# A change to a kernel

A Trainium2 kernel in raw Bass. Each change is traced through the code before it is run; then its result is given, and at the end why.

## The inputs

The reference program's inputs, by name, type and shape:

~~~text
x: float32 [4, 512, 512]
ctx_1024: float32 [4, 512, 256]
L0_attn_w_q: float32 [512, 512]
L0_attn_w_k: float32 [512, 512]
L0_attn_w_v: float32 [512, 512]
L0_attn_w_o: float32 [512, 512]
L0_xattn_in_proj_w: float32 [512, 256]
L0_xattn_conv_w: float32 [512, 4]
L0_xattn_conv_b: float32 [512]
L0_xattn_x_proj_w: float32 [48, 512]
L0_xattn_dt_proj_w: float32 [512, 16]
L0_xattn_dt_proj_b: float32 [512]
L0_xattn_A_log: float32 [512, 16]
L0_xattn_D: float32 [512]
L0_ffn_router_w: float32 [8, 512]
L0_ffn_w_gate: float32 [8, 352, 512]
L0_ffn_w_up: float32 [8, 352, 512]
L0_ffn_w_down: float32 [8, 512, 352]
~~~

## The kernel

This version passes the check below. Parts that the changes do not touch are left out, as marked.

~~~python
from contextlib import ExitStack
import concourse.bass as bass
from concourse import mybir
P = 128
NB, S, E = 4, 512, 512
KT = E // P
TOK = NB * S
TT = TOK // P
TB = S // P
HD, HG = 32, 4
NG = 4
NST = 16
DCX, KC = 256, 2
DC = 4
DR = 16
NBC = 2 * NST
XR = 3 * NBC + DR
TURNS = NB * NG
NE, FI = 8, 352
FK = 3
FL = FI - 2 * P
TILES = (2 * TOK) // P + NE
EPS = 1e-5
ROUND = 1.5 * 2.0**23
KB = 1024
FRONT_DVE, JOIN_DVE = 37, 29
ALU = mybir.AluOpType
ACT = mybir.ActivationFunctionType
AX = mybir.AxisListType.X
# ... lines 30 to 32 left out
U32 = mybir.dt.uint32
MAX_STEP = [[m for m in range(16) if 2 + m // 4 == n] for n in range(NST)]
AT_STEP = [[i for i in range(16) if 7 + i * 9 // 16 == n] for n in range(NST)]
HEAD_STEP = [9, 11, 13, NST]
NDA, NBS, NH, NHC, NPT = 4, 3, 3, 3, 3
class Chain:
    def __init__(self, eng, sem):
        self.eng, self.sem, self.done, self.at, self.n, self.per = eng, sem, 0, 0, 0, None
    def turn(self, i, per):
        self.at, self.n, self.per = i * per + self.done, 0, per
    def ended(self, turns):
        assert self.n == self.per, (self.n, self.per)
        self.done, self.n, self.per = self.done + turns * self.per, 0, None
        self.at = self.done
    def mark(self, ins):
        ins.then_inc(self.sem, 1)
        self.n += 1
        if self.per is None:
            self.done, self.at, self.n = self.done + 1, self.done + 1, 0
        return self.at + self.n
    def link(self, ins):
        self.eng.wait_ge(self.sem, self.mark(ins))
def apart(eng, steps):
    eng.sem_inc(steps, 1)
def decoder_layer(nc, x, ctx_t, w_attn_t, in_w_t, ssm_par, xp_t, dt_w_t, router_t, wg_t, wu_t, wd_t,
                  k_square, k_sel, k_shift, k_route, out):
    x_tok = x.rearrange("b (t p) c -> b p t c", p=P)
    with ExitStack() as ctx:
        base = (nc.sbuf_base + 63) // 64 * 64
        def at(name, offset, shape, dt):
            return nc.alloc_sbuf_tensor_at(name, shape, dt, offset=base + int(offset))
        def psum(name, shape, dt):
            return ctx.enter_context(nc.psum_tensor(name, shape, dt))
        def sem(name):
            return ctx.enter_context(nc.semaphore(name))
        o = 0
        def take(name, shape, dt, size):
            nonlocal o
            t = at(name, o, shape, dt)
            o += size
            return t
        delta = take("delta", [P, 2, S], F32, 4 * KB)
        du = take("du", [P, 2, S], F32, 4 * KB)
        dA = take("dA", [P, NDA, S], F32, NDA * 2 * KB)
        dBu = take("dBu", [P, NDA, S], F32, NDA * 2 * KB)
        Bs = take("Bs", [P, NBS, S], F32, NBS * 2 * KB)
        hC = take("hC", [P, NHC, S], F32, NHC * 2 * KB)
        qf = take("qf", [P, S], F32, 2 * KB)
        kf = take("kf", [P, S], F32, 2 * KB)
        vf = take("vf", [P, TB, HG, HD + 1], F32, 2112)
        pT = take("pT", [P, NPT, S], F32, NPT * 2 * KB)
        sp_ab = take("sp_ab", [P, S], F32, 2 * KB)
        sp_ex = take("sp_ex", [P, S], F32, 2 * KB)
        sp_u1 = take("sp_u1", [P, S], F32, 2 * KB)
        sp_ln = take("sp_ln", [P, S], F32, 2 * KB)
        sp_r = take("sp_r", [P, S], F32, 2 * KB)
        sp_one = take("sp_one", [P, 1], F32, 32)
        dt_wc = take("dt_wc", [XR, P], F32, 512)
        mT = take("mT", [P, S], BF16, KB)
        xqT = take("xqT", [P, KT, TOK], BF16, 16 * KB)
        scale_row = take("scale_row", [P, TOK], F32, 8 * KB)
        assert o <= 88 * KB, o
        f_junk = at("f_junk", 0, [P, KT, E], F32)
        f_xc = at("f_xc", 8 * KB, [P, TB, E], F32)
        f_xm = at("f_xm", 16 * KB, [P, TB, E], F32)
# ... lines 98 to 105 left out
        bcs = at("bcs", 120 * KB, [3 * NBC, TOK], BF16)
        dt_w = at("dt_w", 124 * KB, [XR, E], F32)
        in_w = at("in_w", 126 * KB, [P, KC, E], F32)
        h = at("h", 126 * KB, [P, NH, S], F32)
        xp_w = at("xp_w", 130 * KB, [P, NG, XR], F32)
        Du = at("Du", 134 * KB, [P, S], F32)
        zeros = at("zeros", 132 * KB, [P, E], F32)
        j_z = at("j_z", 120 * KB, [P, TB, E], F32)
        j_x = at("j_x", 128 * KB, [P, TB, E], F32)
        wT = at("wT", 136 * KB, [P, 4, KT, E], BF16)
# ... lines 116 to 121 left out
        identF = take("identF", [P, P], F32, 512)
# ... lines 123 to 125 left out
        triB = take("triB", [P, P], BF16, 256)
        onesF = take("onesF", [P, P], F32, 512)
        onesB = take("onesB", [P, P], BF16, 256)
        sel = take("sel", [3 * NBC, NBC, P], BF16, 8 * KB)
        shift = take("shift", [P, HG, P], BF16, KB)
        par = take("par", [P, NG, DC + 3 + NST], F32, 384)
        negA = take("negA", [P, NG, NST], F32, 256)
# ... lines 133 to 201 left out
        ps_misc, ps_sc, ps_o, ps_y, ps_C, ps_B = bank[0], bank[1:3], bank[3], bank[4], bank[5:7], bank[7]
        slots_x = nc.dram_tensor("slots_x", (TILES * P, E), F32, kind="Internal").ap()
        slots_y = nc.dram_tensor("slots_y", (TILES * P, E), F32, kind="Internal").ap()
        d_const, d_ssm, d_ctx = sem("d_const"), sem("d_ssm"), sem("d_ctx")
        d_w = [sem(f"d_w{i}") for i in range(4)]
        d_x = [sem(f"d_x{i}") for i in range(NB)]
        d_zero, d_route = sem("d_zero"), sem("d_route")
        consts, zeroed = sem("consts"), sem("zeroed")
        wabs_done, wsum_done, wt_done = sem("wabs_done"), sem("wsum_done"), sem("wt_done")
        negA_done = sem("negA_done")
        dve_steps, act_steps, pe_steps = sem("dve_steps"), sem("act_steps"), sem("pe_steps")
# ... lines 213 to 216 left out
            sem, ("f_in", "f_inev", "f_conv", "f_silu", "f_xd", "f_xdev", "f_split"))
        dt_ps, dt_abs, dt_exp, dt_u1, dt_ln, dt_relu, dt_done, du_done = map(
            sem, ("dt_ps", "dt_abs", "dt_exp", "dt_u1", "dt_ln", "dt_relu", "dt_done", "du_done"))
        dA_done, B_ps, B_ev, dBu_done, scan_done, C_ps, hC_done, y_acc, y_ps, y_ev, Du_done = map(
            sem, ("dA_done", "B_ps", "B_ev", "dBu_done", "scan_done", "C_ps", "hC_done", "y_acc",
                  "y_ps", "y_ev", "Du_done"))
        q_ps, q_ev, k_ps, k_ev, v_ps, v_ev, s_ps, max_done, mhl_done, mT_ps, mT_ev = map(
            sem, ("q_ps", "q_ev", "k_ps", "k_ev", "v_ps", "v_ev", "s_ps", "max_done", "mhl_done",
                  "mT_ps", "mT_ev"))
        st_ps, exp_done, pv_done, o_ev, dtw_ev = map(sem, ("st_ps", "exp_done", "pv_done", "o_ev", "dtw_ev"))
        main_done = sem("main_done")
        d_jx, j_used, j_quant, j_tr, j_trev, j_proj, j_x1, j_stats, j_rstd, j_silu, j_zt, j_gate, j_x2 = map(
            sem, ("d_jx", "j_used", "j_quant", "j_tr", "j_trev", "j_proj", "j_x1", "j_stats", "j_rstd",
                  "j_silu", "j_zt", "j_gate", "j_x2"))
        j_stats2, j_rstd2, j_nm2, j_norm, j_nt, j_ntev, j_lg, j_lgev = map(
            sem, ("j_stats2", "j_rstd2", "j_nm2", "j_norm", "j_nt", "j_ntev", "j_lg", "j_lgev"))
# ... lines 233 to 238 left out
        e_tr, e_trev, e_g, e_silu, e_act, e_at, e_atev, e_d, e_dev = map(
            sem, ("e_tr", "e_trev", "e_g", "e_silu", "e_act", "e_at", "e_atev", "e_d", "e_dev"))
# ... lines 241 to 246 left out
        def _(sp):
            for w in range(4):
                sp.dma_start(w_stage[:, w], w_attn_t[w].rearrange("(k p) o -> p k o", p=P)).then_inc(d_w[w], 16)
            sp.dma_start(c_sq[:], k_square.rearrange("k p c -> p k c")).then_inc(d_const, 16)
            sp.dma_start(c_sel[:], k_sel).then_inc(d_const, 16)
            sp.dma_start(c_shift[:], k_shift).then_inc(d_const, 16)
            sp.dma_start(par[:], ssm_par.rearrange("(g p) c -> p g c", p=P)).then_inc(d_ssm, 16)
            sp.dma_start(in_w[:], in_w_t.rearrange("(k p) o -> p k o", p=P)).then_inc(d_ssm, 16)
            sp.dma_start(dt_w[:], dt_w_t).then_inc(d_ssm, 16)
            sp.dma_start(xp_w[:], xp_t.rearrange("(g p) c -> p g c", p=P)).then_inc(d_ssm, 16)
            sp.dma_start(rw[:], router_t.rearrange("(k p) e -> p k e", p=P)).then_inc(d_const, 16)
            for b in range(NB):
                sp.dma_start(xa[:, b * TB:(b + 1) * TB], x_tok[b]).then_inc(d_x[b], 16)
            sp.dma_start(f_ctx[:], ctx_t.rearrange("b (k p) l -> p (b k) l", p=P).rearrange(
                "p (b k) l -> p b k l", k=KC)).then_inc(d_ctx, 16)
            sp.wait_ge(zeroed, 1)
            sp.dma_start(slots_x.rearrange("(t p) c -> p t c", p=P),
                         zeros[:, None, :].broadcast_to([P, TILES, E])).then_inc(d_zero, 16)
            sp.wait_ge(main_done, 4)
            with sp.Fori(0, NB) as b:
                sp.wait_ge(j_used, b + 1)
                sp.dma_start(j_x[:], x_tok[b]).then_inc(d_jx, 16)
            sp.dma_start(wg[:], wg_t.rearrange("e (k p) i -> p (e k) i", p=P).rearrange(
                "p (e k) i -> p e k i", k=KT)).then_inc(d_wg, 16)
            sp.dma_start(wu[:], wu_t.rearrange("e (k p) i -> p (e k) i", p=P).rearrange(
                "p (e k) i -> p e k i", k=KT)).then_inc(d_wu, 16)
            sp.wait_ge(j_lgev, NB + 1)
            sp.dma_start(c_route[:], k_route).then_inc(d_route, 16)
            for c in range(2):
                sp.dma_start(wd[:, :, c], wd_t[:, c * P:(c + 1) * P, :].rearrange("e p o -> p e o")).then_inc(d_wd, 16)
            sp.dma_start(wd[0:FL, :, 2], wd_t[:, 2 * P:FI, :].rearrange("e p o -> p e o")).then_inc(d_wd, 16)
            for c in range(4):
                sp.wait_ge(sc_done[c], 8 * TT)
            slots_xt = slots_x.rearrange("(t p) c -> t p c", p=P)
            with sp.Fori(0, TILES // 2) as i:
                for c in range(2):
                    sp.wait_ge(e_tr, i * 2 + c + 1)
                    sp.dma_start(e_x[:, c], slots_xt[i * 2 + c]).then_inc(d_ex[c], 16)
            for c in range(4):
                sp.wait_ge(d_out[c], 16 * (TT // 4))
        @block.gpsimd
        def _(pool):
            own = Chain(pool, pool_own)
            nc.gpsimd.memset(zeros[:], 0.0).then_inc(zeroed, 1)
            nc.gpsimd.memset(onesF[:], 1.0).then_inc(consts, 1)
            nc.gpsimd.memset(onesB[:], 1.0).then_inc(consts, 1)
            own.link(nc.gpsimd.memset(halfs[:], -0.5))
            pool.sem_inc(dBu_done, NBS)
            with pool.Fori(0, NB) as b:
                pool.wait_ge(f_stats, b + 1)
                nc.gpsimd.tensor_tensor(rstd[:], vare[:], halfs[:], ALU.pow).then_inc(f_rstd, 1)
            def softplus_end(nx, par_, i):
                pool.wait_ge(dt_u1, i)
                own.link(nc.gpsimd.tensor_tensor(sp_ab[:], sp_u1[:], sp_one[:, 0:1].broadcast_to([P, S]), ALU.subtract))
                own.link(nc.gpsimd.tensor_tensor(sp_ex[:], sp_ex[:], sp_ab[:], ALU.subtract))
                pool.wait_ge(dt_relu, i)
                own.link(nc.gpsimd.tensor_tensor(sp_ab[:], sp_ex[:], sp_r[:], ALU.add))
                pool.wait_ge(dt_ln, i)
                own.link(nc.gpsimd.tensor_tensor(delta[:, par_], sp_ab[:], sp_ln[:], ALU.add))
                pool.sem_inc(dt_done, 1)
                nc.gpsimd.tensor_tensor(du[:, par_], delta[:, par_], uy[:, nx], ALU.mult).then_inc(du_done, 1)
            pool.wait_ge(f_split, NB)
            own.link(nc.gpsimd.memset(sp_one[:], 1.0))
            softplus_end(0, 0, 1)
            with pool.Fori(0, TURNS // 2) as pair:
              own.turn(pair, 8)
              for c in range(2):
                it = pair * 2 + c
                pool.wait_ge(du_done, it + 1)
                for n in range(NST):
                    pool.wait_ge(B_ev, it * NST + n + 2)
                    pool.wait_ge(scan_done, it * NST + n + 1)
                    nc.gpsimd.tensor_tensor(dBu[:, n % NDA], du[:, c], Bs[:, n % NBS],
                                            ALU.mult).then_inc(dBu_done, 1)
                    if n == 10:
                        softplus_end((it + 1) % TURNS, 1 - c, it + 2)
            own.ended(TURNS // 2)
            pool.wait_ge(du_done, TURNS + 1)
            pool.sem_inc(main_done, 1)
            with pool.Fori(0, NB) as b:
                pool.wait_ge(j_stats, b + 1)
                nc.gpsimd.tensor_tensor(rstd[:], vare[:], halfs[:], ALU.pow).then_inc(j_rstd, 1)
                pool.wait_ge(j_stats2, b + 1)
                nc.gpsimd.tensor_tensor(rs2[:, bass.ts(b, TB)], vare[:], halfs[:], ALU.pow).then_inc(j_rstd2, 1)
            pool.wait_ge(r_slots, 1)
            pool.wait_ge(d_zero, 16)
            for t in range(TT):
                pool.wait_ge(r_norm, t + 1)
                for j in range(2):
                    pool.indirect_dma_start(
                        out=slots_x, out_offset=bass.IndirectOffsetOnAxis(ap=slot[:, j, t:t + 1], axis=0),
                        in_=j_n4[:, t % 4], in_offset=None).then_inc(sc_done[t % 4], 16)
            for c in range(2):
                pool.wait_ge(d_ey[c], 16 * (TILES // 2) + 16)
            for t in range(TT):
                if t >= 4:
                    pool.wait_ge(o_done, t - 3)
                for j in range(2):
                    pool.indirect_dma_start(
                        out=o_r[:, t % 4, j], out_offset=None, in_=slots_y,
                        in_offset=bass.IndirectOffsetOnAxis(ap=slot[:, j, t:t + 1], axis=0)).then_inc(g_row[t % 4], 16)
        @block.scalar
        def _(act):
# ... lines 350 to 361 left out
            with act.Fori(0, NB) as b:
# ... lines 363 to 376 left out
                for g in range(NG):
                    act.wait_ge(f_conv, b * NG + g + 1)
                    nc.scalar.activation(uy[:, b * NG + g], f_cv[:, g % 2], ACT.Silu).then_inc(f_silu, 1)
                act.wait_ge(f_xd, b + 1)
                nc.scalar.activation(xd[:, bass.ts(b, S)], bank[5][0:XR, :], ACT.Copy).then_inc(f_xdev, 1)
            dtb = DC + 1
            def softplus_mid(g, i):
                act.wait_ge(dt_relu, i)
                nc.scalar.activation(sp_ab[:], ps_misc[:], ACT.Abs, bias=par[:, g, dtb:dtb + 1]).then_inc(dt_abs, 1)
                act.wait_ge(dt_abs, i)
                nc.scalar.activation(sp_ex[:], sp_ab[:], ACT.Exp, scale=-1.0).then_inc(dt_exp, 1)
                act.wait_ge(dt_exp, i)
                nc.scalar.activation(sp_u1[:], sp_ex[:], ACT.Copy, bias=1.0).then_inc(dt_u1, 1)
                act.wait_ge(dt_u1, i)
                nc.scalar.activation(sp_ln[:], sp_u1[:], ACT.Ln).then_inc(dt_ln, 1)
            act.wait_ge(f_split, NB)
            softplus_mid(0, 1)
            act.wait_ge(vf_ones, 1)
            with act.Fori(0, TURNS) as it:
                b, g = it // NG, it % NG
                act.wait_ge(dt_done, it + 1)
                for n in range(NST):
                    act.wait_ge(scan_done, it * NST + n + 1)
                    nc.scalar.activation(dA[:, n % NDA], delta[:, it % 2], ACT.Exp,
                                         scale=negA[:, g, n:n + 1]).then_inc(dA_done, 1)
                    act.wait_ge(B_ps, it * NST + n + 1)
                    act.wait_ge(dBu_done, it * NST + n + 1)
                    nc.scalar.activation(Bs[:, n % NBS], ps_B[:], ACT.Copy).then_inc(B_ev, 1)
                    if n == 0:
                        act.wait_ge(y_ps, it + 1)
                        nc.scalar.activation(Du[:], uy[:, it], ACT.Identity,
                                             scale=par[:, g, DC + 2:DC + 3]).then_inc(Du_done, 1)
                    if n == 3:
                        act.wait_ge(v_ps, it + 1)
# ... lines 411 to 415 left out
                    if n == 5:
                        nc.scalar.activation(dt_wc[:], dt_w[:, bass.ds((it + 1) % NG * P, P)], ACT.Copy).then_inc(dtw_ev, 1)
                    if n == 7:
                        act.wait_ge(mT_ps, it + 1)
                        nc.scalar.activation(mT[0:2 * HG], ps_misc.bitcast(BF16)[0:2 * HG, 0:S], ACT.Copy).then_inc(mT_ev, 1)
                    if n == 9:
                        softplus_mid((it + 1) % NG, it + 2)
                    for i in AT_STEP[n]:
                        hh, kt = i // TB, i % TB
                        w = S - kt * P
                        act.wait_ge(st_ps, it * 16 + i + 1)
                        act.wait_ge(pv_done, it * 16 + i + 1)
                        nc.scalar.activation(pT[:, i % NPT, 0:w], ps_sc[i % 2][:, 0:w], ACT.Exp).then_inc(exp_done, 1)
                act.wait_ge(y_ps, it + 2)
                apart(act, act_steps)
                nc.scalar.activation(uy[:, it], ps_y[:], ACT.Copy).then_inc(y_ev, 1)
            act.wait_ge(y_ev, TURNS + 1)
            act.sem_inc(main_done, 1)
            with act.Fori(0, NB) as b:
# ... lines 435 to 445 left out
                def norm_back(t):
                    act.wait_ge(j_nt, b * TB + t + 3)
                    nc.scalar.activation(j_nT[:, t % 2], bank[5 + t % 2][:], ACT.Copy).then_inc(j_ntev, 1)
# ... lines 449 to 465 left out
            def transposed(j, c):
                act.wait_ge(e_tr, j + 3)
                act.wait_ge(e_g, j + 1)
                nc.scalar.activation(e_xT[:, c], bank[0][:], ACT.Copy).then_inc(e_trev, 1)
            def silu(j, c):
                act.wait_ge(e_g, j + 3)
                act.wait_ge(e_act, j + 1)
                nc.scalar.activation(e_s[:, c], bank[1 + c][:, 0:FI], ACT.Silu).then_inc(e_silu, 1)
            def store(j, c):
                act.wait_ge(e_dev, j + 3)
                act.dma_start(slots_yt[j], e_y[:, c]).then_inc(d_ey[c], 16)
# ... lines 477 to 491 left out
        @block.tensor
        def _(pe):
            mm = nc.tensor.matmul
            for free, count in ((y_acc, NHC), (y_ps, 1), (pv_done, NPT), (j_zt, 1), (j_nt, 2), (e_tr, 2),
                                (e_g, 2), (e_at, 2), (e_d, 2)):
                pe.sem_inc(free, count)
            pe.wait_ge(consts, 3)
            pe.wait_ge(wabs_done, 4)
            mm(bank[6][:, 0:4], onesF[:], wstat[:, 0, :], start=True, stop=True).then_inc(wsum_done, 1)
            pe.wait_ge(d_ssm, 64)
            pe.wait_ge(d_ctx, 16)
# ... lines 503 to 525 left out
            pe.wait_ge(wt_done, 4)
            pe.wait_ge(vf_ones, 1)
            mm(ps_misc[:], dt_w[:, 0:P], xd[:, 0:S], start=True, stop=True).then_inc(dt_ps, 1)
            with pe.Fori(0, TURNS) as it:
                b, g = it // NG, it % NG
                def accumulate(n):
                    pe.wait_ge(hC_done, it * NST + n + 3)
                    if n == 0:
                        pe.wait_ge(y_ev, it + 1)
                    for t in range(TB):
                        last = mm(ps_y[:, t * P:(t + 1) * P], hC[:, n % NHC, t * P:(t + 1) * P], identF[:],
                                  start=n == 0 and t == 0, stop=False, is_transpose=True, skip_group_check=True)
                    last.then_inc(y_acc, 1)
                def scores(m):
                    hh, qt = m // TB, m % TB
                    if m == 0:
                        pe.wait_ge(exp_done, it * 16 + 1)
                        pe.wait_ge(k_ev, it + 1)
                    if m >= 2:
                        pe.wait_ge(max_done, it * 16 + m - 1)
                    w = (qt + 1) * P
                    r = slice(hh * HD, (hh + 1) * HD)
                    mm(ps_sc[m % 2][:, 0:w], qf[r, qt * P:(qt + 1) * P], kf[r, 0:w],
                       start=True, stop=False, skip_group_check=True)
                    mm(ps_sc[m % 2][:, w - P:w], identB[:], maskQ[:], start=False, stop=True,
                       skip_group_check=True).then_inc(s_ps, 1)
                def scores_t(i):
                    hh, kt = i // TB, i % TB
# ... lines 554 to 556 left out
                    if i >= 2:
                        pe.wait_ge(exp_done, it * 16 + i)
                    w = S - kt * P
                    r = slice(hh * HD, (hh + 1) * HD)
                    mm(ps_sc[i % 2][:, 0:w], kf[r, kt * P:(kt + 1) * P], qf[r, kt * P:S],
                       start=True, stop=False, skip_group_check=True)
                    mm(ps_sc[i % 2][:, 0:P], identB[:], maskK[:], start=False, stop=False, skip_group_check=True)
                    mm(ps_sc[i % 2][:, 0:w], shift[:, hh], mT[:, kt * P:S], start=False, stop=True,
                       skip_group_check=True).then_inc(st_ps, 1)
                def values(i):
                    hh, kt = i // TB, i % TB
                    pe.wait_ge(exp_done, it * 16 + i + 2)
                    if kt == 0:
                        pe.wait_ge(o_ev, it * HG + hh + 1)
                    for qt in range(kt, TB):
                        last = mm(ps_o[:, qt * (HD + 1):(qt + 1) * (HD + 1)], pT[:, i % NPT, (qt - kt) * P:(qt - kt + 1) * P],
                                  vf[:, kt, hh], start=kt == 0 and qt == 0, stop=kt == qt, skip_group_check=True)
                    last.then_inc(pv_done, 1)
                for n in range(NST):
                    pe.wait_ge(B_ev, it * NST + n + 1)
                    mm(ps_B[:], sel[:, n], bcs[:, bass.ds(b * S, S)], start=True, stop=True).then_inc(B_ps, 1)
                    pe.wait_ge(hC_done, it * NST + n + 1)
                    mm(ps_C[n % 2][:], sel[:, NST + n], bcs[:, bass.ds(b * S, S)], start=True, stop=True).then_inc(C_ps, 1)
                    if n >= 2:
                        accumulate(n - 2)
                    if n == 0:
                        pe.wait_ge(dt_abs, it + 1)
                        pe.wait_ge(dt_relu, it + 1)
                        for k in range(KT):
                            last = mm(ps_misc[:], wT[:, 0, k, bass.ds(g * P, P)], xqT[:, k, bass.ds(b * S, S)],
# ... lines 587 to 614 left out
                    if n == 7:
                        pe.wait_ge(mT_ev, it + 1)
                        pe.wait_ge(dtw_ev, it + 1)
                        mm(ps_misc[:], dt_wc[:], xd[:, bass.ds((it + 1) % TURNS // NG * S, S)],
                           start=True, stop=True).then_inc(dt_ps, 1)
                values(15)
                accumulate(14)
                accumulate(15)
                pe.wait_ge(Du_done, it + 1)
                for t in range(TB):
                    last = mm(ps_y[:, t * P:(t + 1) * P], Du[:, t * P:(t + 1) * P], identF[:],
                              start=False, stop=True, is_transpose=True, skip_group_check=True)
                last.then_inc(y_ps, 1)
            pe.wait_ge(y_ps, TURNS + 1)
            pe.sem_inc(main_done, 1)
            with pe.Fori(0, NB) as b:
                for t in range(TB):
# ... lines 632 to 650 left out
                def logits(t):
                    pe.wait_ge(j_ntev, b * TB + t + 3)
                    for k in range(KT):
                        last = mm(bank[7][:, t * NE:(t + 1) * NE], j_nT[:, t % 2, k * P:(k + 1) * P], rw[:, k],
                                  start=k == 0, stop=k == KT - 1)
                    return last
# ... lines 657 to 673 left out
            def rows_t(j, c, half):
                pe.wait_ge(d_ex[c], half * 16 + 16)
                pe.wait_ge(e_trev, j + 1)
                for k in range(KT):
                    last = nc.tensor.transpose(bank[0][:, k * P:(k + 1) * P], e_x[:, c, k * P:(k + 1) * P], identF[:])
                last.then_inc(e_tr, 1)
            def gate_up(j, c):
                pe.wait_ge(e_trev, j + 2)
                pe.wait_ge(e_act, j + 1)
                apart(pe, pe_steps)
                e = pe.value_load(tile_e[0:1, bass.ds(j, 1)], min_val=0, max_val=NE - 1)
                for k in range(KT):
                    mm(bank[1 + c][:, 0:FI], e_xT[:, c, k * P:(k + 1) * P], wg[:, e, k], start=k == 0, stop=k == KT - 1)
                for k in range(KT):
                    last = mm(bank[3 + c][:, 0:FI], e_xT[:, c, k * P:(k + 1) * P], wu[:, e, k],
                              start=k == 0, stop=k == KT - 1)
                last.then_inc(e_g, 1)
            def act_t(j, c):
                pe.wait_ge(e_act, j + 3)
                pe.wait_ge(e_atev, j + 1)
                for f in range(FK):
                    w = P if f < FK - 1 else FL
                    last = nc.tensor.transpose(bank[5][0:w, f * P:(f + 1) * P], e_a[:, c, f * P:f * P + w], identF[:])
                last.then_inc(e_at, 1)
            def down(j, c):
                pe.wait_ge(e_atev, j + 2)
                pe.wait_ge(e_dev, j + 1)
                apart(pe, pe_steps)
                e = pe.value_load(tile_e[0:1, bass.ds(j, 1)], min_val=0, max_val=NE - 1)
                for f in range(FK):
                    w = P if f < FK - 1 else FL
                    last = mm(bank[6 + c][:], e_aT[0:w, c, f], wd[0:w, e, f], start=f == 0, stop=f == FK - 1)
                last.then_inc(e_d, 1)
# ... lines 707 to 725 left out
        def _(dve):
# ... lines 727 to 729 left out
                                (j_lgev, 1), (e_act, 2), (e_atev, 1), (e_dev, 2)):
                dve.sem_inc(free, count)
            own.link(v.memset(f_xp[:, :, 0:DC - 1], 0.0))
            dve.wait_ge(d_const, 64)
            v.tensor_copy(identF[:], c_sq[:, 0])
            v.tensor_copy(identB[:], c_sq[:, 0])
            v.tensor_copy(maskQ[:], c_sq[:, 1])
# ... lines 737 to 751 left out
            with dve.Fori(0, NB) as b:
# ... lines 753 to 797 left out
                apart(dve, dve_steps)
                v.tensor_copy(bcs[2 * NBC:, cols], f_r1[2 * NBC:3 * NBC]).then_inc(f_split, 1)
            own.ended(NB)
            def relu(g, i):
                dve.wait_ge(dt_ps, i)
                v.tensor_scalar(sp_r[:], ps_misc[:], par[:, g, DC + 1:DC + 2], 0.0, ALU.add, ALU.max).then_inc(dt_relu, 1)
            dve.wait_ge(f_split, NB)
            v.memset(mT[:], 0.0)
            v.memset(vf[:, :, :, HD:], 1.0).then_inc(vf_ones, 1)
            relu(0, 1)
            with dve.Fori(0, TURNS) as it:
                own.turn(it, 1 + HG)
                b, g = it // NG, it % NG
                def times_C(n):
                    dve.wait_ge(scan_done, it * NST + n + 1 + NDA)
                    dve.wait_ge(C_ps, it * NST + n + 1)
                    dve.wait_ge(y_acc, it * NST + n + 1)
                    v.tensor_tensor(hC[:, n % NHC], h[:, n % NH], ps_C[n % 2][:], ALU.mult).then_inc(hC_done, 1)
                def head_out(hh):
                    dve.wait_ge(pv_done, it * 16 + (hh + 1) * TB + NPT)
                    po = ps_o[:, 0:TB * (HD + 1)].rearrange("p (t d) -> p t d", d=HD + 1)
                    own.link(v.reciprocal(rden[:], po[:, :, HD]))
                    v.tensor_tensor(xa[:, bass.ts(b, TB), bass.ds(g * P + hh * HD, HD)], po[:, :, 0:HD],
                                    rden[:, :, None].broadcast_to([P, TB, HD]), ALU.mult).then_inc(o_ev, 1)
                for n in range(NST):
                    dve.wait_ge(hC_done, it * NST + n + 2 - NH + 1)
                    dve.wait_ge(dA_done, it * NST + n + 1)
                    dve.wait_ge(dBu_done, it * NST + n + 1 + NBS)
                    v.tensor_tensor_scan(h[:, n % NH], dA[:, n % NDA], dBu[:, n % NDA], 0.0,
                                         ALU.mult, ALU.add).then_inc(scan_done, 1)
                    if n >= 1:
                        times_C(n - 1)
                    if n == 0:
                        dve.wait_ge(q_ps, it + 1)
                        v.scalar_tensor_tensor(out=qf[:], in0=ps_misc[:], scalar=cqk[:, 0:1],
                                               in1=scale_row[:, bass.ts(b, S)], op0=ALU.mult, op1=ALU.mult).then_inc(q_ev, 1)
                    if n == 1:
                        dve.wait_ge(k_ps, it + 1)
                        v.tensor_tensor(kf[:], ps_misc[:], scale_row[:, bass.ts(b, S)], ALU.mult).then_inc(k_ev, 1)
                    for m in MAX_STEP[n]:
                        hh, qt = m // TB, m % TB
                        dve.wait_ge(s_ps, it * 16 + m + 1)
                        v.tensor_reduce(mx[:, qt, hh:hh + 1], ps_sc[m % 2][:, 0:(qt + 1) * P], AX, ALU.max).then_inc(max_done, 1)
                    if n == 5:
                        dve.wait_ge(max_done, it * 16 + 16)
                        own.link(v.tensor_copy(mhl[:, :, 0:HG], mx[:]))
                        v.tensor_tensor(mhl[:, :, HG:], mx[:], mhl[:, :, 0:HG], ALU.subtract).then_inc(mhl_done, 1)
                    if n == 8:
                        relu((it + 1) % NG, it + 2)
                    if n in HEAD_STEP:
                        head_out(HEAD_STEP.index(n))
                times_C(NST - 1)
# ... lines 850 to 853 left out
            def stats(b, done):
                apart(dve, dve_steps)
                for t in range(TB):
                    own.mark(v.bn_stats(bn6[:, t], xa[:, b * TB + t]))
                dve.wait_ge(dve_own, own.at + own.n)
                apart(dve, dve_steps)
                for t in range(TB):
                    own.mark(v.bn_aggr(mv[:, t], bn6[:, t]))
                dve.wait_ge(dve_own, own.at + own.n)
                v.tensor_scalar(vare[:], mv[:, :, 1], EPS, None, ALU.add).then_inc(done, 1)
# ... lines 864 to 900 left out
            def over_e(a):
                return a[:, :, None].broadcast_to([P, TT, NE])
# ... lines 903 to 946 left out
            def act(j, c):
                dve.wait_ge(e_silu, j + 1)
                dve.wait_ge(e_at, j + 1)
                v.tensor_tensor(e_a[:, c], e_s[:, c], bank[3 + c][:, 0:FI], ALU.mult).then_inc(e_act, 1)
            def act_back(j, c):
                dve.wait_ge(e_at, j + 3)
                dve.wait_ge(e_d, j + 1)
                v.tensor_copy(e_aT[:, c, 0:FK - 1], bank[5][:, 0:(FK - 1) * P].rearrange("p (f c) -> p f c", c=P))
                v.tensor_copy(e_aT[0:FL, c, FK - 1], bank[5][0:FL, (FK - 1) * P:FK * P]).then_inc(e_atev, 1)
            def rows_out(j, c, half):
                dve.wait_ge(e_d, j + 3)
                dve.wait_ge(d_ey[c], half * 16 + 16)
                v.tensor_copy(e_y[:, c], bank[6 + c][:]).then_inc(e_dev, 1)
# ... lines 960 to 981 left out
def kernel(x, ctx_1024, L0_attn_w_q, L0_attn_w_k, L0_attn_w_v, L0_attn_w_o, L0_xattn_in_proj_w, L0_xattn_conv_w,
# ... lines 983 to 1006 left out
    a["k_sel"] = np.tile(np.eye(NBC, dtype=f), (3, 1))
    sh = np.zeros((P, HG, P), f)
    for r in range(2 * HG):
        sh[r, r % HG] = -1
    a["k_shift"] = sh
    keep = np.ones((NE, TT), f)
    keep[:, 0] = 0
    row = np.concatenate([np.tile(np.arange(NE, dtype=f), TT), keep.ravel(), np.repeat(np.arange(TILES, dtype=f), NE)])
    a["k_route"] = np.tile(row, (P, 1))
    nc = bacc.Bacc("TRN2", target_bir_lowering=False, num_devices=1)
    arrays = {f"in_{n}": np.ascontiguousarray(v) for n, v in a.items()}
    args = {n: nc.dram_tensor(f"in_{n}", v.shape, mybir.dt.from_np(v.dtype), kind="ExternalInput").ap()
            for n, v in a.items()}
    out = nc.dram_tensor("out", (TOK, E), F32, kind="ExternalOutput").ap()
# ... lines 1021 to 1024 left out
~~~

## The check

Each version is built for the chip and then run in the instruction-level simulator with its race detector on. The run must end, and the outputs must be finite and agree with the reference within bounds. A version can fail by a data race, a semaphore race, a deadlock, NaN or inf, wrong values, a read of memory that it has not written, or a refusal by the build. The simulator fills memory that was never written with NaN and refuses most reads of bytes that still belong to an earlier tile.

## Change 1, to the kernel above

~~~diff
--- before.py
+++ after.py
@@ -33,8 +33,9 @@
 U32 = mybir.dt.uint32
 MAX_STEP = [[m for m in range(16) if 2 + m // 4 == n] for n in range(NST)]
 AT_STEP = [[i for i in range(16) if 7 + i * 9 // 16 == n] for n in range(NST)]
+QZ_STEP = {4: [0], 5: [1], 9: [2], 11: [3]}
 HEAD_STEP = [9, 11, 13, NST]
-NDA, NBS, NH, NHC, NPT = 4, 3, 3, 3, 3
+NDA, NBS, NH, NHC, NPT = 4, 4, 3, 4, 3
 class Chain:
     def __init__(self, eng, sem):
         self.eng, self.sem, self.done, self.at, self.n, self.per = eng, sem, 0, 0, 0, None
@@ -55,7 +56,7 @@
 def apart(eng, steps):
     eng.sem_inc(steps, 1)
 def decoder_layer(nc, x, ctx_t, w_attn_t, in_w_t, ssm_par, xp_t, dt_w_t, router_t, wg_t, wu_t, wd_t,
-                  k_square, k_sel, k_shift, k_route, out):
+                  k_square, k_sel, k_shift, k_head, k_route, out):
     x_tok = x.rearrange("b (t p) c -> b p t c", p=P)
     with ExitStack() as ctx:
         base = (nc.sbuf_base + 63) // 64 * 64
@@ -79,19 +80,19 @@
         hC = take("hC", [P, NHC, S], F32, NHC * 2 * KB)
         qf = take("qf", [P, S], F32, 2 * KB)
         kf = take("kf", [P, S], F32, 2 * KB)
+        q16 = take("q16", [P, S], BF16, KB)
+        k16 = take("k16", [P, S], BF16, KB)
         vf = take("vf", [P, TB, HG, HD + 1], F32, 2112)
         pT = take("pT", [P, NPT, S], F32, NPT * 2 * KB)
         sp_ab = take("sp_ab", [P, S], F32, 2 * KB)
         sp_ex = take("sp_ex", [P, S], F32, 2 * KB)
         sp_u1 = take("sp_u1", [P, S], F32, 2 * KB)
-        sp_ln = take("sp_ln", [P, S], F32, 2 * KB)
-        sp_r = take("sp_r", [P, S], F32, 2 * KB)
         sp_one = take("sp_one", [P, 1], F32, 32)
         dt_wc = take("dt_wc", [XR, P], F32, 512)
         mT = take("mT", [P, S], BF16, KB)
         xqT = take("xqT", [P, KT, TOK], BF16, 16 * KB)
         scale_row = take("scale_row", [P, TOK], F32, 8 * KB)
-        assert o <= 88 * KB, o
+        assert o <= 86 * KB, o
         f_junk = at("f_junk", 0, [P, KT, E], F32)
         f_xc = at("f_xc", 8 * KB, [P, TB, E], F32)
         f_xm = at("f_xm", 16 * KB, [P, TB, E], F32)
@@ -109,6 +110,7 @@
         h = at("h", 126 * KB, [P, NH, S], F32)
         xp_w = at("xp_w", 130 * KB, [P, NG, XR], F32)
         Du = at("Du", 134 * KB, [P, S], F32)
+        qz = [at("qz0", 86 * KB, [P, S], F32), at("qz1", 132 * KB, [P, S], F32)]
         zeros = at("zeros", 132 * KB, [P, E], F32)
         j_z = at("j_z", 120 * KB, [P, TB, E], F32)
         j_x = at("j_x", 128 * KB, [P, TB, E], F32)
@@ -126,6 +128,7 @@
         triB = take("triB", [P, P], BF16, 256)
         onesF = take("onesF", [P, P], F32, 512)
         onesB = take("onesB", [P, P], BF16, 256)
+        headm = take("headm", [P, HG], F32, 32)
         sel = take("sel", [3 * NBC, NBC, P], BF16, 8 * KB)
         shift = take("shift", [P, HG, P], BF16, KB)
         par = take("par", [P, NG, DC + 3 + NST], F32, 384)
@@ -223,6 +226,7 @@
         q_ps, q_ev, k_ps, k_ev, v_ps, v_ev, s_ps, max_done, mhl_done, mT_ps, mT_ev = map(
             sem, ("q_ps", "q_ev", "k_ps", "k_ev", "v_ps", "v_ev", "s_ps", "max_done", "mhl_done",
                   "mT_ps", "mT_ev"))
+        q16_done, k16_done, qz_done = sem("q16_done"), sem("k16_done"), sem("qz_done")
         st_ps, exp_done, pv_done, o_ev, dtw_ev = map(sem, ("st_ps", "exp_done", "pv_done", "o_ev", "dtw_ev"))
         main_done = sem("main_done")
         d_jx, j_used, j_quant, j_tr, j_trev, j_proj, j_x1, j_stats, j_rstd, j_silu, j_zt, j_gate, j_x2 = map(
@@ -250,6 +254,7 @@
             sp.dma_start(c_sq[:], k_square.rearrange("k p c -> p k c")).then_inc(d_const, 16)
             sp.dma_start(c_sel[:], k_sel).then_inc(d_const, 16)
             sp.dma_start(c_shift[:], k_shift).then_inc(d_const, 16)
+            sp.dma_start(headm[:], k_head).then_inc(d_const, 16)
             sp.dma_start(par[:], ssm_par.rearrange("(g p) c -> p g c", p=P)).then_inc(d_ssm, 16)
             sp.dma_start(in_w[:], in_w_t.rearrange("(k p) o -> p k o", p=P)).then_inc(d_ssm, 16)
             sp.dma_start(dt_w[:], dt_w_t).then_inc(d_ssm, 16)
@@ -300,9 +305,9 @@
                 own.link(nc.gpsimd.tensor_tensor(sp_ab[:], sp_u1[:], sp_one[:, 0:1].broadcast_to([P, S]), ALU.subtract))
                 own.link(nc.gpsimd.tensor_tensor(sp_ex[:], sp_ex[:], sp_ab[:], ALU.subtract))
                 pool.wait_ge(dt_relu, i)
-                own.link(nc.gpsimd.tensor_tensor(sp_ab[:], sp_ex[:], sp_r[:], ALU.add))
+                own.link(nc.gpsimd.tensor_tensor(sp_ab[:], sp_ex[:], du[:, par_], ALU.add))
                 pool.wait_ge(dt_ln, i)
-                own.link(nc.gpsimd.tensor_tensor(delta[:, par_], sp_ab[:], sp_ln[:], ALU.add))
+                own.link(nc.gpsimd.tensor_tensor(delta[:, par_], delta[:, par_], sp_ab[:], ALU.add))
                 pool.sem_inc(dt_done, 1)
                 nc.gpsimd.tensor_tensor(du[:, par_], delta[:, par_], uy[:, nx], ALU.mult).then_inc(du_done, 1)
             pool.wait_ge(f_split, NB)
@@ -380,7 +385,7 @@
                 act.wait_ge(f_xd, b + 1)
                 nc.scalar.activation(xd[:, bass.ts(b, S)], bank[5][0:XR, :], ACT.Copy).then_inc(f_xdev, 1)
             dtb = DC + 1
-            def softplus_mid(g, i):
+            def softplus_mid(g, i, to):
                 act.wait_ge(dt_relu, i)
                 nc.scalar.activation(sp_ab[:], ps_misc[:], ACT.Abs, bias=par[:, g, dtb:dtb + 1]).then_inc(dt_abs, 1)
                 act.wait_ge(dt_abs, i)
@@ -388,20 +393,28 @@
                 act.wait_ge(dt_exp, i)
                 nc.scalar.activation(sp_u1[:], sp_ex[:], ACT.Copy, bias=1.0).then_inc(dt_u1, 1)
                 act.wait_ge(dt_u1, i)
-                nc.scalar.activation(sp_ln[:], sp_u1[:], ACT.Ln).then_inc(dt_ln, 1)
+                nc.scalar.activation(delta[:, to], sp_u1[:], ACT.Ln).then_inc(dt_ln, 1)
             act.wait_ge(f_split, NB)
-            softplus_mid(0, 1)
+            nc.scalar.preload_act_table_set("natural_log_exp_and_others")
+            softplus_mid(0, 1, 0)
             act.wait_ge(vf_ones, 1)
+            act.wait_ge(B_ps, 1)
+            nc.scalar.activation(Bs[:, 0], ps_B[:], ACT.Copy).then_inc(B_ev, 1)
+            act.wait_ge(dt_done, 1)
+            for n in range(2):
+                nc.scalar.activation(dA[:, n], delta[:, 0], ACT.Exp, scale=negA[:, 0, n:n + 1]).then_inc(dA_done, 1)
             with act.Fori(0, TURNS) as it:
                 b, g = it // NG, it % NG
-                act.wait_ge(dt_done, it + 1)
                 for n in range(NST):
-                    act.wait_ge(scan_done, it * NST + n + 1)
-                    nc.scalar.activation(dA[:, n % NDA], delta[:, it % 2], ACT.Exp,
-                                         scale=negA[:, g, n:n + 1]).then_inc(dA_done, 1)
-                    act.wait_ge(B_ps, it * NST + n + 1)
-                    act.wait_ge(dBu_done, it * NST + n + 1)
-                    nc.scalar.activation(Bs[:, n % NBS], ps_B[:], ACT.Copy).then_inc(B_ev, 1)
+                    act.wait_ge(B_ps, it * NST + n + 2)
+                    act.wait_ge(dBu_done, it * NST + n + 2)
+                    nc.scalar.activation(Bs[:, (n + 1) % NBS], ps_B[:], ACT.Copy).then_inc(B_ev, 1)
+                    if n == NST - 2:
+                        act.wait_ge(dt_done, it + 2)
+                    act.wait_ge(scan_done, it * NST + n + 3)
+                    nx = it if n < NST - 2 else it + 1
+                    nc.scalar.activation(dA[:, (n + 2) % NDA], delta[:, nx % 2], ACT.Exp,
+                                         scale=negA[:, nx % NG, (n + 2) % NST:(n + 2) % NST + 1]).then_inc(dA_done, 1)
                     if n == 0:
                         act.wait_ge(y_ps, it + 1)
                         nc.scalar.activation(Du[:], uy[:, it], ACT.Identity,
@@ -419,12 +432,12 @@
                         act.wait_ge(mT_ps, it + 1)
                         nc.scalar.activation(mT[0:2 * HG], ps_misc.bitcast(BF16)[0:2 * HG, 0:S], ACT.Copy).then_inc(mT_ev, 1)
                     if n == 9:
-                        softplus_mid((it + 1) % NG, it + 2)
+                        softplus_mid((it + 1) % NG, it + 2, (it + 1) % 2)
                     for i in AT_STEP[n]:
                         hh, kt = i // TB, i % TB
                         w = S - kt * P
                         act.wait_ge(st_ps, it * 16 + i + 1)
-                        act.wait_ge(pv_done, it * 16 + i + 1)
+                        act.wait_ge(pv_done, it * 16 + (i + 1 if i else NPT))
                         nc.scalar.activation(pT[:, i % NPT, 0:w], ps_sc[i % 2][:, 0:w], ACT.Exp).then_inc(exp_done, 1)
                 act.wait_ge(y_ps, it + 2)
                 apart(act, act_steps)
@@ -526,6 +539,7 @@
             pe.wait_ge(wt_done, 4)
             pe.wait_ge(vf_ones, 1)
             mm(ps_misc[:], dt_w[:, 0:P], xd[:, 0:S], start=True, stop=True).then_inc(dt_ps, 1)
+            mm(ps_B[:], sel[:, 0], bcs[:, 0:S], start=True, stop=True).then_inc(B_ps, 1)
             with pe.Fori(0, TURNS) as it:
                 b, g = it // NG, it % NG
                 def accumulate(n):
@@ -534,18 +548,19 @@
                         pe.wait_ge(y_ev, it + 1)
                     for t in range(TB):
                         last = mm(ps_y[:, t * P:(t + 1) * P], hC[:, n % NHC, t * P:(t + 1) * P], identF[:],
-                                  start=n == 0 and t == 0, stop=False, is_transpose=True, skip_group_check=True)
+                                  start=n == 0 and t == 0, stop=n == NST - 1, is_transpose=True, skip_group_check=True)
                     last.then_inc(y_acc, 1)
                 def scores(m):
                     hh, qt = m // TB, m % TB
                     if m == 0:
                         pe.wait_ge(exp_done, it * 16 + 1)
-                        pe.wait_ge(k_ev, it + 1)
+                        pe.wait_ge(q16_done, it + 1)
+                        pe.wait_ge(k16_done, it + 1)
                     if m >= 2:
                         pe.wait_ge(max_done, it * 16 + m - 1)
                     w = (qt + 1) * P
                     r = slice(hh * HD, (hh + 1) * HD)
-                    mm(ps_sc[m % 2][:, 0:w], qf[r, qt * P:(qt + 1) * P], kf[r, 0:w],
+                    mm(ps_sc[m % 2][:, 0:w], q16[r, qt * P:(qt + 1) * P], k16[r, 0:w],
                        start=True, stop=False, skip_group_check=True)
                     mm(ps_sc[m % 2][:, w - P:w], identB[:], maskQ[:], start=False, stop=True,
                        skip_group_check=True).then_inc(s_ps, 1)
@@ -557,8 +572,9 @@
                     if i >= 2:
                         pe.wait_ge(exp_done, it * 16 + i)
                     w = S - kt * P
-                    r = slice(hh * HD, (hh + 1) * HD)
-                    mm(ps_sc[i % 2][:, 0:w], kf[r, kt * P:(kt + 1) * P], qf[r, kt * P:S],
+                    if kt == 0:
+                        pe.wait_ge(qz_done, it * HG + hh + 1)
+                    mm(ps_sc[i % 2][:, 0:w], kf[:, kt * P:(kt + 1) * P], qz[hh % 2][:, kt * P:S],
                        start=True, stop=False, skip_group_check=True)
                     mm(ps_sc[i % 2][:, 0:P], identB[:], maskK[:], start=False, stop=False, skip_group_check=True)
                     mm(ps_sc[i % 2][:, 0:w], shift[:, hh], mT[:, kt * P:S], start=False, stop=True,
@@ -573,12 +589,18 @@
                                   vf[:, kt, hh], start=kt == 0 and qt == 0, stop=kt == qt, skip_group_check=True)
                     last.then_inc(pv_done, 1)
                 for n in range(NST):
-                    pe.wait_ge(B_ev, it * NST + n + 1)
-                    mm(ps_B[:], sel[:, n], bcs[:, bass.ds(b * S, S)], start=True, stop=True).then_inc(B_ps, 1)
+                    pe.wait_ge(B_ev, it * NST + n + 2)
+                    b_n = b if n < NST - 1 else (it + 1) % TURNS // NG
+                    mm(ps_B[:], sel[:, (n + 1) % NST], bcs[:, bass.ds(b_n * S, S)], start=True, stop=True).then_inc(B_ps, 1)
                     pe.wait_ge(hC_done, it * NST + n + 1)
                     mm(ps_C[n % 2][:], sel[:, NST + n], bcs[:, bass.ds(b * S, S)], start=True, stop=True).then_inc(C_ps, 1)
                     if n >= 2:
                         accumulate(n - 2)
+                    if n == 4:
+                        pe.wait_ge(Du_done, it + 1)
+                        for t in range(TB):
+                            mm(ps_y[:, t * P:(t + 1) * P], Du[:, t * P:(t + 1) * P], identF[:], start=False, stop=False,
+                               is_transpose=True, skip_group_check=True)
                     if n == 0:
                         pe.wait_ge(dt_abs, it + 1)
                         pe.wait_ge(dt_relu, it + 1)
@@ -617,14 +639,10 @@
                         pe.wait_ge(dtw_ev, it + 1)
                         mm(ps_misc[:], dt_wc[:], xd[:, bass.ds((it + 1) % TURNS // NG * S, S)],
                            start=True, stop=True).then_inc(dt_ps, 1)
-                values(15)
                 accumulate(14)
                 accumulate(15)
-                pe.wait_ge(Du_done, it + 1)
-                for t in range(TB):
-                    last = mm(ps_y[:, t * P:(t + 1) * P], Du[:, t * P:(t + 1) * P], identF[:],
-                              start=False, stop=True, is_transpose=True, skip_group_check=True)
-                last.then_inc(y_ps, 1)
+                pe.sem_inc(y_ps, 1)
+                values(15)
             pe.wait_ge(y_ps, TURNS + 1)
             pe.sem_inc(main_done, 1)
             with pe.Fori(0, NB) as b:
@@ -730,7 +748,7 @@
                                 (j_lgev, 1), (e_act, 2), (e_atev, 1), (e_dev, 2)):
                 dve.sem_inc(free, count)
             own.link(v.memset(f_xp[:, :, 0:DC - 1], 0.0))
-            dve.wait_ge(d_const, 64)
+            dve.wait_ge(d_const, 80)
             v.tensor_copy(identF[:], c_sq[:, 0])
             v.tensor_copy(identB[:], c_sq[:, 0])
             v.tensor_copy(maskQ[:], c_sq[:, 1])
@@ -798,13 +816,13 @@
                 apart(dve, dve_steps)
                 v.tensor_copy(bcs[2 * NBC:, cols], f_r1[2 * NBC:3 * NBC]).then_inc(f_split, 1)
             own.ended(NB)
-            def relu(g, i):
+            def relu(g, i, to):
                 dve.wait_ge(dt_ps, i)
-                v.tensor_scalar(sp_r[:], ps_misc[:], par[:, g, DC + 1:DC + 2], 0.0, ALU.add, ALU.max).then_inc(dt_relu, 1)
+                v.tensor_scalar(du[:, to], ps_misc[:], par[:, g, DC + 1:DC + 2], 0.0, ALU.add, ALU.max).then_inc(dt_relu, 1)
             dve.wait_ge(f_split, NB)
             v.memset(mT[:], 0.0)
             v.memset(vf[:, :, :, HD:], 1.0).then_inc(vf_ones, 1)
-            relu(0, 1)
+            relu(0, 1, 0)
             with dve.Fori(0, TURNS) as it:
                 own.turn(it, 1 + HG)
                 b, g = it // NG, it % NG
@@ -820,7 +838,7 @@
                     v.tensor_tensor(xa[:, bass.ts(b, TB), bass.ds(g * P + hh * HD, HD)], po[:, :, 0:HD],
                                     rden[:, :, None].broadcast_to([P, TB, HD]), ALU.mult).then_inc(o_ev, 1)
                 for n in range(NST):
-                    dve.wait_ge(hC_done, it * NST + n + 2 - NH + 1)
+                    dve.wait_ge(hC_done, it * NST + (n if n else 2))
                     dve.wait_ge(dA_done, it * NST + n + 1)
                     dve.wait_ge(dBu_done, it * NST + n + 1 + NBS)
                     v.tensor_tensor_scan(h[:, n % NH], dA[:, n % NDA], dBu[:, n % NDA], 0.0,
@@ -831,9 +849,15 @@
                         dve.wait_ge(q_ps, it + 1)
                         v.scalar_tensor_tensor(out=qf[:], in0=ps_misc[:], scalar=cqk[:, 0:1],
                                                in1=scale_row[:, bass.ts(b, S)], op0=ALU.mult, op1=ALU.mult).then_inc(q_ev, 1)
+                        dve.wait_ge(q_ev, it + 1)
+                        apart(dve, dve_steps)
+                        v.tensor_copy(q16[:], qf[:]).then_inc(q16_done, 1)
                     if n == 1:
                         dve.wait_ge(k_ps, it + 1)
                         v.tensor_tensor(kf[:], ps_misc[:], scale_row[:, bass.ts(b, S)], ALU.mult).then_inc(k_ev, 1)
+                        dve.wait_ge(k_ev, it + 1)
+                        apart(dve, dve_steps)
+                        v.tensor_copy(k16[:], kf[:]).then_inc(k16_done, 1)
                     for m in MAX_STEP[n]:
                         hh, qt = m // TB, m % TB
                         dve.wait_ge(s_ps, it * 16 + m + 1)
@@ -842,8 +866,15 @@
                         dve.wait_ge(max_done, it * 16 + 16)
                         own.link(v.tensor_copy(mhl[:, :, 0:HG], mx[:]))
                         v.tensor_tensor(mhl[:, :, HG:], mx[:], mhl[:, :, 0:HG], ALU.subtract).then_inc(mhl_done, 1)
+                    if n in QZ_STEP:
+                        for hh in QZ_STEP[n]:
+                            if hh >= 2:
+                                dve.wait_ge(st_ps, it * 16 + (hh - 1) * TB)
+                            else:
+                                dve.wait_ge(exp_done, it * 16 + 1)
+                            v.tensor_scalar(qz[hh % 2][:], qf[:], headm[:, hh:hh + 1], None, ALU.mult).then_inc(qz_done, 1)
                     if n == 8:
-                        relu((it + 1) % NG, it + 2)
+                        relu((it + 1) % NG, it + 2, (it + 1) % 2)
                     if n in HEAD_STEP:
                         head_out(HEAD_STEP.index(n))
                 times_C(NST - 1)
@@ -1009,6 +1040,7 @@
     for r in range(2 * HG):
         sh[r, r % HG] = -1
     a["k_shift"] = sh
+    a["k_head"] = np.repeat(np.eye(HG, dtype=f), HD, axis=0)
     keep = np.ones((NE, TT), f)
     keep[:, 0] = 0
     row = np.concatenate([np.tile(np.arange(NE, dtype=f), TT), keep.ravel(), np.repeat(np.arange(TILES, dtype=f), NE)])
~~~

### Trace

1. Hunks in order.
- `QZ_STEP` is new; NBS and NHC go from 3 to 4.
- SBUF: q16/k16 added; `sp_ln`, `sp_r` removed; limit 86 KB; `qz0` at 86 KB, `qz1` at 132 KB; `headm` taken later.
- Semaphores `q16_done`, `k16_done`, `qz_done` added; `d_const` gets one more DMA, its wait becomes 80.
- Softplus: relu lands in `du[:, to]`, Ln in `delta[:, to]`; the pool adds in place.
- ScalarE: table preload; `Bs` runs one step ahead, `dA` two ahead; the pT wait changes at i = 0.
- TensorE: a prelude B matmul, then B one index ahead; scores in bf16; `scores_t` over all 128 rows with `qz`; Du transposes moved to n == 4; `y_ps` raised by `pe.sem_inc`; `values(15)` moved last.
- VectorE: scan wait changed, q16/k16/qz writes added. Host: `k_head`.

2. Space in bytes. delta, du, dA, dBu, Bs, hC: 4+4+8+8+8+8 = 40 KB. qf, kf, q16, k16: 6 KB, giving 46. pT gives 52, three sp buffers 58, mT 59, xqT 75, scale_row 83 KB = 84992. Adding 2112 + 32 + 512 = 2656 gives 87648, at most 88064. The assert holds, and `qz0` starts at 88064, past the end of scale_row.

3. B pipeline. The pool waits `B_ev >= it*16+n+2` for index n, so B_ev starts at 1. Prelude: B_ps 1, B_ev 2. PE n=0 waits B_ev 2 and writes index 1; ScalarE n=0 waits B_ps 2. The slot of index G = n+1 was last read at G-4; with dBu_done starting at 4, that read is done at G+1 = n+2, the value waited for. At it=7, n=15 the pair is B_ps 129 and dBu_done 129. Last trip: B_ps 257 exists and dBu_done 257 is below the total 260. It closes.

4. dA pipeline. `times_C` shows scan_done starting at NDA = 4. Index G = n+2 needs scan G-4, count G+1 = n+3, as written. The last wait is 258 of 260. For n=14 `dt_done >= it+2` is supplied by `softplus_end(..., it+2)` at pool step 10; that chain has four links a turn, so `own.turn(pair, 8)` still counts. The last turn asks for 17, and 17 softplus ends exist.

5. hC and h. hC_done starts at 2 (`accumulate` waits n+3). With NHC 4, index G needs y_acc G+1, as `times_C` waits. Scan n=0 overwrites h slot 0, held by n=15; hC 15 completes at it*16+2, exactly the new n=0 wait. Slot 1 (n=13) and slot 2 (n=14) need it*16 and it*16+1, covered by n=1 and n=2. No cycle: that count comes from `times_C(15)`, earlier in the same queue.

6. Is `du[:, to]` still read when relu overwrites it at n=8? Its old readers are the pool's dBu of turn it-1, and the scan at n=8 already waited `dBu_done >= it*16+12`. The pool reads the relu value after `dt_relu`, links, then overwrites it. Ln into `delta[:, to]` follows the previous turn's dA reads, all consumed by scans that the dA waits cover; the pool's in-place add waits dt_ln. Closed.

7. Scores and qz. q16 waits q_ev, k16 waits k_ev, and PE m=0 waits for both, so each bf16 copy is written before its read; both matmul operands are bf16. `headm` is [128,4] from `np.repeat(np.eye(4),32,axis=0)`, which zeroes the other heads; its DMA is covered by 5*16 = 80. hh=0 and 1 wait `exp_done >= it*16+1`, meaning all earlier exps, so the earlier transposed scores have finished reading. hh=2 at n=9 waits st_ps it*16+4 (i=3, step 8); hh=3 at n=11 waits it*16+8 (i=7, step 10). Heads 2 and 3 start at i=8 (step 11) and i=12 (step 13), so no cycle. Parts of `scores_t` are left out; its qz wait is printed.

8. pT. pv_done starts at 3. At i=0 slot 0 was held by i=15 of the turn before, done at it*16+3, which is the new wait. i=1 follows 13 (slot 1) and i=2 follows 14 (slot 2). The moved `values(15)` comes before the next turn's step 7. Closed.

9. End of turn on TensorE. The removed code ended the Du transposes with `last.then_inc(y_ps, 1)`, carried by the last write to ps_y. The new lines are `accumulate(14)`, `accumulate(15)`, `pe.sem_inc(y_ps, 1)`, `values(15)`. Does anything hold the increment until accumulate(15) has written? Before it PE waits only `hC_done >= it*16+18`, which orders the inputs. The completion signal of accumulate(15) is `y_acc`, on `last`; PE does not wait on it. The Trainium skill's PSUM page states that the sequencer waits only for prior instructions to be dispatched, so this bare `pe.sem_inc`, which does not ride on the producing matmul and stands behind no wait for it, can fire while it is in flight.

10. The reader. ScalarE does `act.wait_ge(y_ps, it + 2)`, then `apart(act, act_steps)`, then `activation(uy[:, it], ps_y[:], ACT.Copy)`. Turn 0: y_ps starts at 1, the standalone increment makes it 2, and the copy may read bank 4 while the last transposes write it. Could another wait order them? ScalarE's other waits at n=15 are B_ps, dBu_done, scan_done, st_ps and pv_done. pv_done at i=15 is 16, met by values(12). All come from matmuls issued before accumulate(15). VectorE waits y_acc for hC slots, but the first wait covering index 15 is in the next turn. The edge is missing in every turn, and both sides touch bank 4 in the same quadrants. Other uses of a bare `sem_inc` stand behind a wait, such as `pe.wait_ge(y_ps, TURNS + 1)` before main_done, or `own.link` before dt_done; here no such wait stands.

11. Du moved to n == 4: PE waits `Du_done >= it+1`, ScalarE makes it at its n=0, and accumulate(0) with start ran at n=2. Adding Du in the middle of the group leaves the sum the same. Closed.

12. `qz1` and `zeros` share 132 to 134 KB. SP's DMA reads zeros into slots_x and raises d_zero; the only printed wait on it is the pool's, after the main loop. VectorE writes qz1 in turn 0 at n=5. Does a printed wait order that write after the DMA's read? None does. Before the change h ended at 132 KB and Du began at 134, so this hole stayed untouched in the main loop. Parts of the VectorE front are left out, so this is a second, less certain race of the same kind.

13. Weighing. The counted semaphores advance without a cycle and space fits. The missing order between accumulate(15) and the ps_y copy lies wholly in printed lines and recurs each turn; the qz1 overlap may be met even earlier, in turn 0. Both are unordered accesses to the same memory, so the race detector is expected to report a data race.

Verdict before the run: it fails with a data race (chance of passing: 4 in 100).

### Result

The version failed with a data race.

~~~text
RaceCondition: Single-core race (core 0)
WRITE(qz1_87) without proper synchronization with prior op READ(zeros_88) that updates d_zero to 16, but this WRITE only waited on d_zero >= 0. The prior op is SDMA packets on HWDGE queue of SP (qSPDynamicHW) engines 0,1,2,3,4,5,6,7,8,9,10,11,12,13,14,15 (#18 on engine 0).
Prior Instruction I-192 :  SP DMACopy wait:S[zeroed]>=1 out=[dt.float32@slots_x_set:[[512, 128], [65536, 40], [1, 512]]] in=[dt.float32@zeros_88_set:[[512, 128], [0, 40], [1, 512]]] queue=qSPDynamicHW mode=Copy oob_is_err=True cce_op=AluOpType.bypass single_packet=False ant_dge_precooked=True  update:S[d_zero]+=16
Current Instruction I-3292 : DVE TensorScalarPtr wait:S[exp_done]>=R[DVE_tmp_3156] out=[dt.float32@qz1_87_set:[[512, 128], [1, 512]]] in=[dt.float32@qf_55_set:[[512, 128], [1, 512]], dt.float32@headm_104_set+1:[[4, 128], [1, 1]]] op0=AluOpType.mult reverse0=False op1=AluOpType.bypass reverse1=False apply_transpose=False is_tensor_scalar_addr=False is_scalar_tensor_tensor=False is_tensor_tensor_scan=False negate_second_output=False  update:S[qz_done]++1
~~~

## Trying a fix

Step 12 found it: DVE I-3292 writes `qz1` while SP I-192's DMA may still read `zeros`; d_zero must reach 16, but the write waited for 0. Wait once before the loop. Step 9's bare `y_ps` increment needs `y_acc` at NHC plus 16 per finished turn.

~~~diff
--- before.py
+++ after.py
@@ -642,4 +642,5 @@
                 accumulate(14)
                 accumulate(15)
+                pe.wait_ge(y_acc, it * NST + NST + NHC)
                 pe.sem_inc(y_ps, 1)
                 values(15)
@@ -824,4 +825,5 @@
             v.memset(vf[:, :, :, HD:], 1.0).then_inc(vf_ones, 1)
             relu(0, 1, 0)
+            dve.wait_ge(d_zero, 16)
             with dve.Fori(0, TURNS) as it:
                 own.turn(it, 1 + HG)
~~~

The zeros DMA waits only for the pool's memset, so VectorE's wait for d_zero 16 cannot close a cycle and precedes every qz1 write. In turn 0 y_acc starts at 4 and reaches 20 with accumulate(15), exactly the wait; each later turn adds 16. That orders ps_y and Du before y_ps. The remaining risk is another overlap with buffers in left-out lines, because the SBUF layout moved. Chance of passing: 76 in 100.

The patched version passed the check.

The run confirms that the reported race is gone; the patched version was not run on a chip. The check had reported no `y_ps` race before, and no run tested that hunk alone. The patch cures both by real order and keeps change 1. It gives up overlap: `values(15)` now issues only after accumulate(15) completes. The new wait and increment could follow `values(15)`, whose exps ScalarE issues before its `y_ps` wait; no run tried that order.

## Why change 1 failed

What decides is the rule of the Trainium skill's DMA page that only the full increment of 16 says that a transfer has finished. Before the change, `h` ended at 132 KB and `Du` began at 134 KB, so the main loop left those bytes alone. For `y_ps` the rule is that an increment signals completion when it rides on the producing matmul or on a drain, or when it stands behind a wait on that matmul's count.

On a chip the hazard is real, since nothing orders the write behind the read. Whether the DMA is still reading then, and whether a spoiled `slots_x` row would reach the output, is not run and not settled by the printed lines.

The trace in hindsight. The forecast before the run was right, but the trace ranked another pair first; step 12 had the reported one, calling it "a second, less certain race".
Step 6 is false: "the scan at n=8 already waited `dBu_done >= it*16+12`"; n+1+NBS is 8+1+4 = 13. The closure stands.
Step 10 is false: "Other uses of a bare `sem_inc` stand behind a wait"; `pe.sem_inc(free, count)` stands before PE's first wait. Its "All come from matmuls issued before accumulate(15)" is false too: of the waits it lists, `dBu_done` is raised by the pool's multiplies and `scan_done` by VectorE's scans. At n=15 they ask for it*16+17 and it*16+18, met by indices 12 and 13, so they still order nothing behind accumulate(15).
Step 11's "leaves the sum the same" holds only up to fp32 rounding, since the order of the additions changes. Its ordering argument stands.
The result settles step 12's doubt over the left-out VectorE front. The `y_ps` race of steps 9 and 10 was not reported, so no run shows it.

To carry over. When a change puts a new buffer into a hole of a hand-made SBUF map, list every tensor at those bytes and require the new writer to be ordered after every earlier access to them. For a DMA that may still be reading or writing there, a wait for its full completion count gives that order, made by the writer itself or by an engine that the writer then waits for.
